# A change to a kernel

A Trainium2 kernel in raw Bass. Each change is traced through the code before it is run; then its result is given, and at the end why.

## The inputs

The reference program's inputs, by name, type and shape:

~~~text
dense_ctx: float32 [512, 16]
ids: int32 [512, 32]
tbl_0: float32 [1000, 128]
tbl_1: float32 [1250, 128]
tbl_2: float32 [1250, 128]
tbl_3: float32 [125000, 128]
tbl_4: float32 [12500, 128]
tbl_5: float32 [1000, 128]
tbl_6: float32 [12500, 128]
tbl_7: float32 [12500, 128]
tbl_8: float32 [12500, 128]
tbl_9: float32 [12500, 128]
tbl_10: float32 [1250, 128]
tbl_11: float32 [1000, 128]
tbl_12: float32 [1000, 128]
tbl_13: float32 [1000, 128]
tbl_14: float32 [1250, 128]
tbl_15: float32 [12500, 128]
tbl_16: float32 [1250, 128]
tbl_17: float32 [1250, 128]
tbl_18: float32 [1250, 128]
tbl_19: float32 [12500, 128]
tbl_20: float32 [12500, 128]
tbl_21: float32 [1000, 128]
tbl_22: float32 [1000, 128]
tbl_23: float32 [1000, 128]
tbl_24: float32 [1250, 128]
tbl_25: float32 [1250, 128]
tbl_26: float32 [1000, 128]
tbl_27: float32 [1000, 128]
tbl_28: float32 [1000, 128]
tbl_29: float32 [1250, 128]
tbl_30: float32 [1250, 128]
tbl_31: float32 [1250, 128]
W_top1: float32 [512, 512]
b_top1: float32 [512]
W_top2: float32 [512, 256]
b_top2: float32 [256]
W_top3: float32 [256, 1]
~~~

## The kernel

This version passes the check below.

~~~python
import concourse.bass as bass
from concourse import mybir
from contextlib import ExitStack
P = 128
B, F, D = 512, 32, 128
ROWS = [1000, 1250, 1250, 125000, 12500, 1000, 12500, 12500, 12500, 12500, 1250, 1000, 1000, 1000,
        1250, 12500, 1250, 1250, 1250, 12500, 12500, 1000, 1000, 1000, 1250, 1250, 1000, 1000,
        1000, 1250, 1250, 1250]
PICK = 14
PICKED = sorted(range(F), key=lambda f: (ROWS[f], f))[:PICK]
GATHERED = [f for f in range(F) if f not in PICKED]
SLOTS = GATHERED + PICKED
GF = len(GATHERED)
KR = [-(-ROWS[f] // P) for f in PICKED]
KRMAX = max(KR)
CHUNK0 = [sum(KR[:t]) for t in range(PICK + 1)]
STEPS = sorted(set(KR))
PIECE = 2
PIECES0 = KR[0] // PIECE
LOW_CUT, HOT_CUT = [4, 4, 2], [3]
def cut(k, sizes):
    at = [0]
    while at[-1] < k:
        at.append(min(k, at[-1] + sizes[min(len(at), len(sizes)) - 1]))
    return list(zip(at[:-1], at[1:]))
LOWS = [cut(KR[0], [PIECE])] + [cut(k, LOW_CUT) for k in KR[1:]]
LOW0 = [sum(len(p) for p in LOWS[:t]) for t in range(PICK + 1)]
BY_ACT = [2, 2, 2, 2, 2, 2, 2, 2, 2, 2, 2, 3, 3, 3]
TWOS = -(-PICK // 2)
ACT0 = [sum(BY_ACT[:t]) for t in range(PICK + 1)]
ACT_K0 = [KR[0] - BY_ACT[0]] + [0] * (PICK - 1)
DVE_K0 = [0] + BY_ACT[1:]
GRP, BLK = 64, 128
GROUPS, BLOCKS = B // GRP, B // BLK
TB, SUB = 4, 32
MORE = GF - 4 * TB
BANKS = 1 + BLK // SUB
NB = BLOCKS * BANKS
TILES = [TB if k % BANKS else MORE for k in range(NB)]
TILE0 = [sum(TILES[:k]) for k in range(NB + 1)]
TURNED = PICK - 1
TABLES_HELD, IDS_HELD, HOT, AWAY, ROWS_HELD = 3, 4, 16, 8, 4
CTX = 16
PAIR_K = 16
PC = F * PAIR_K // P
H1, H2 = 512, 256
N1, N2 = H1 // P, H2 // P
PARTS = [(0, 2), (2, 3), (3, 4)]
def build(nc, row_ids, pick_ids, tables, picked, context, w1, w2, small, y):
    f32, f32r, i32, i16 = mybir.dt.float32, mybir.dt.float32r, mybir.dt.int32, mybir.dt.int16
    ALU = mybir.AluOpType
    ACT = mybir.ActivationFunctionType
    ctx = ExitStack()
    with ctx:
        def sb(name, shape, dt):
            return ctx.enter_context(nc.sbuf_tensor(name, shape, dt))
        def pb(name):
            return ctx.enter_context(nc.psum_tensor(name, [P, B], f32))
        def sem(name):
            return ctx.enter_context(nc.semaphore(name))
        ident = sb("ident", [P, P], f32)
        id_sb = sb("id_sb", [P, 2, TILE0[NB]], i32)
        row_no = sb("row_no", [P, TILE0[NB]], i32)
        rows = sb("rows", [P, ROWS_HELD, TB, D], f32)
        emb = sb("emb", [P, B, F], f32)
        own_row_i = sb("own_row_i", [P, len(STEPS), KRMAX], i32)
        less_row = sb("less_row", [P, len(STEPS), KRMAX], f32)
        pick_id = sb("pick_id", [P, IDS_HELD, B], i16)
        home = sb("home", [P, 2, 2 * F, BLK // 4], f32)
        table = home[:, :, :, :].rearrange("p i c g -> p (i c g)")[:, 0:TABLES_HELD * KRMAX * D].rearrange(
            "p (t n) -> p t n", t=TABLES_HELD)
        high = sb("high", [P, TABLES_HELD, KRMAX * D], f32r)
        low = sb("low", [P, TABLES_HELD, KRMAX * D], f32r)
        onehot = sb("onehot", [P, HOT, B], f32r)
        away = sb("away", [P, AWAY, B], mybir.dt.float16)
        dot_sb = home
        pairs = sb("pairs", [P, BLOCKS, 4, PC, BLK // 4], f32)
        w1_sb = sb("w1_sb", [P, PC, H1], f32)
        w2_sb = sb("w2_sb", [P, N1, H2], f32)
        small_sb = sb("small_sb", [P, N1 + 2 * N2], f32)
        h1 = sb("h1", [P, N1, B], f32)
        h2 = sb("h2", [P, N2, B], f32)
        y_row = sb("y_row", [1, B], f32)
        b1 = small_sb[:, 0:N1]
        b2 = small_sb[:, N1:N1 + N2]
        w3 = small_sb[:, N1 + N2:N1 + 2 * N2]
        turn_ps = [pb(f"turn_ps{i}") for i in range(2)]
        free_ps = [pb(f"free_ps{i}") for i in range(2)]
        two_ps = [ctx.enter_context(nc.psum_tensor(f"two_ps{i}", [P, 2, B], f32)) for i in range(2)]
        pick_ps = [two_ps[(TWOS - 1) % 2][:, i, :] for i in range(2)]
        dot_ps = [free_ps, [two_ps[TWOS % 2][:, i, :] for i in range(2)]]
        own_ps = dot_ps[0][0][:, 0:len(STEPS) * KRMAX].rearrange("p (i k) -> p i k", k=KRMAX)
        h1_ps = [[pick_ps[r % 2][:, BLK * n:BLK * (n + 1)] for n in range(N1)] for r in range(BLOCKS - 1)]
        h1_ps += [[bank[:, 0:BLK] for bank in (turn_ps[0], turn_ps[1], dot_ps[0][1], dot_ps[1][0])]]
        h2_ps = [[dot_ps[0][0][:, 2 * BLK * n:2 * BLK * (n + 1)] for n in range(N2)],
                 [pick_ps[1][:, BLK * n:BLK * (n + 1)] for n in range(N2)],
                 [bank[:, 0:BLK] for bank in (dot_ps[1][1], dot_ps[0][0])]]
        y_ps = [pick_ps[0][0:1, 0:2 * BLK], pick_ps[0][0:1, 2 * BLK:3 * BLK], pick_ps[1][0:1, 0:BLK]]
        last_dot_ps = [dot_ps[1][1], dot_ps[0][1]]
        LAST = BLOCKS - 1
        dot_out = [nc.dram_tensor(f"dot_out{r}", (4, F * (F + 1), BLK // 4), f32).ap() for r in range(BLOCKS)]
        row_ids_in = sem("row_ids_in")
        pick_ids_in = [sem(f"pick_ids_in{t}") for t in range(PICK)]
        piece_in = [sem(f"piece_in{j}") for j in range(PIECES0)]
        table_in = [sem(f"table_in{t}") for t in range(PICK)]
        context_in = sem("context_in")
        weights_in = sem("weights_in")
        rows_in = [sem(f"rows_in{i}") for i in range(ROWS_HELD)]
        stored = sem("stored")
        ident_ready = sem("ident_ready")
        own_rows_made = sem("own_rows_made")
        own_row_ready = sem("own_row_ready")
        less_row_ready = sem("less_row_ready")
        row_no_ready = sem("row_no_ready")
        high_ready = sem("high_ready")
        low_ready = sem("low_ready")
        onehot_dve = sem("onehot_dve")
        away_ready = sem("away_ready")
        onehot_act = sem("onehot_act")
        picked_done = sem("picked_done")
        pick_emb_ready = sem("pick_emb_ready")
        turned = sem("turned")
        emb_ready = sem("emb_ready")
        last_emb_dve = sem("last_emb_dve")
        dots = sem("dots")
        dots_act = sem("dots_act")
        dots_dve = sem("dots_dve")
        dots_stored = [sem(f"dots_stored{r}") for r in range(BLOCKS)]
        pairs_in = [sem(f"pairs_in{r}") for r in range(BLOCKS)]
        h1_done = sem("h1_done")
        h1_act = sem("h1_act")
        h1_dve = sem("h1_dve")
        h2_done = sem("h2_done")
        h2_act = sem("h2_act")
        h2_dve = sem("h2_dve")
        y_done = sem("y_done")
        y_copied = sem("y_copied")
        def width(t):
            return KR[t] * D
        def by_dve(t):
            return CHUNK0[t] - ACT0[t]
        def samples(part):
            r0, r1 = PARTS[part]
            return slice(BLK * r0, BLK * r1)
        def copy_dots(copy, grp, j):
            at = GRP // 4 * (grp % 2) + GRP // 8 * j
            return copy(dot_sb[:, grp // 2 % 2, :, at:at + GRP // 8],
                        dot_ps[grp % 2][j][:, :].rearrange("p (g c) -> p c g", c=2 * F))
        def dots_store(queue, r, s):
            queue.dma_start(dot_out[r][s, 0:F * F, :].rearrange("(a j) g -> a j g", j=F),
                            dot_sb[32 * s:32 * s + 32, r % 2, F * (s % 2):F * (s % 2) + F, :]
                            ).then_inc(dots_stored[r], 16)
        def pairs_load(queue, r, q):
            skewed = dot_out[r].rearrange("s (a x) g -> a s x g", x=F + 1)
            queue.dma_start(pairs[32 * q:32 * q + 32, r, :, :, :].rearrange("a s c g -> a s (c g)"),
                            skewed[:, :, 1 + PC * q:1 + PC * (q + 1), :].rearrange("a s c g -> a s (c g)")
                            ).then_inc(pairs_in[r], 16)
        def copy_last_emb(copy, half):
            out = emb[:, B - SUB:B, 8 * half:8 * half + 8].rearrange("p b (i f) -> p i b f", i=TB // 2)
            return copy(out, turn_ps[(NB - 1 + half) % 2][:, 0:2 * P].rearrange("p (i b f) -> p i b f", i=TB // 2, f=4))
        def copy_last_dots(copy, half):
            at = BLK // 4 - GRP // 8 + GRP // 16 * half
            return copy(dot_sb[:, LAST % 2, :, at:at + GRP // 16],
                        last_dot_ps[half][:, 0:B // 2].rearrange("p (g c) -> p c g", c=2 * F))
        block = ctx.enter_context(nc.Block())
        @block.sync
        def _(sp):
            def ids_load(t):
                if t >= IDS_HELD:
                    sp.wait_ge(onehot_dve, by_dve(t - IDS_HELD + 1))
                    sp.wait_ge(away_ready, ACT0[t - IDS_HELD + 1])
                sp.dma_start(pick_id[:, t % IDS_HELD, :], pick_ids[:, t, :]).then_inc(pick_ids_in[t], 16)
            def table_load(t):
                if t >= TABLES_HELD:
                    sp.wait_ge(low_ready, LOW0[t - TABLES_HELD + 1])
                sp.dma_start(table[:, t % TABLES_HELD, 0:width(t)],
                             picked[P * CHUNK0[t]:P * CHUNK0[t + 1], :].rearrange("(p k) d -> p (k d)", k=KR[t])
                             ).then_inc(table_in[t], 16)
            sp.dma_start(id_sb[:, :, :], row_ids).then_inc(row_ids_in, 16)
            first = picked[0:P * KR[0], :].rearrange("(p k) d -> p (k d)", k=KR[0])
            n = PIECE * D
            for j in range(PIECES0):
                sp.dma_start(table[:, 0, n * j:n * (j + 1)], first[:, n * j:n * (j + 1)]).then_inc(piece_in[j], 16)
            table_load(1)
            for t in range(2, PICK):
                ids_load(t)
                table_load(t)
            for r in range(BLOCKS):
                sp.dma_start(dot_out[r][:, F * F:F * F + CTX, :], context[r]).then_inc(context_in, 16)
            sp.dma_start(small_sb[:, :], small).then_inc(weights_in, 16)
            for c in (0, 2):
                sp.dma_start(w1_sb[:, c:c + 2, :], w1[:, c:c + 2, :]).then_inc(weights_in, 16)
            sp.dma_start(w2_sb[:, :, :], w2.rearrange("(c p) n -> p c n", p=P)).then_inc(weights_in, 16)
            sp.wait_ge(context_in, 16 * BLOCKS)
            def block_out(r):
                sp.wait_ge(dots_act, 2 * r + 2 + (r == LAST))
                sp.wait_ge(dots_dve, 2 * r + 2)
                for s in mine(r):
                    dots_store(sp, r, s)
            def block_in(r):
                sp.wait_ge(dots_stored[r], 64)
                for q in mine(r):
                    pairs_load(sp, r, q)
            def mine(r):
                return range(4 if r == 2 else 2)
            block_out(0)
            block_in(0)
            block_out(1)
            block_in(1)
            block_out(2)
            block_in(2)
            block_out(LAST)
            block_in(LAST)
            sp.wait_ge(y_copied, 2)
            sp.dma_start(y.rearrange("b o -> o b"), y_row[:, :]).then_inc(stored, 16)
            sp.wait_ge(stored, 16)
        @block.gpsimd
        def _(pool):
            for i, k in enumerate(STEPS):
                pool.iota(own_row_i[:, i, 0:k], [[1, k]], base=0, channel_multiplier=k).then_inc(own_rows_made, 1)
            pool.memset(ident[:, :], 0.0).then_inc(ident_ready, 1)
            pool.wait_ge(ident_ready, 1)
            pool.affine_select(out=ident[:, :], in_=ident[:, :], compare_op=ALU.not_equal, fill=1.0,
                               base=0, pattern=[[-1, P]], channel_multiplier=1).then_inc(ident_ready, 1)
            pool.wait_ge(row_no_ready, 1)
            for k in range(NB):
                if k >= ROWS_HELD:
                    pool.wait_ge(turned, k - ROWS_HELD + 1)
                for i in range(TILES[k]):
                    c = TILE0[k] + i
                    pool.indirect_dma_start(
                        rows[:, k % ROWS_HELD, i, :], None, tables,
                        bass.IndirectOffsetOnAxis(ap=row_no[:, c:c + 1], axis=0)
                    ).then_inc(rows_in[k % ROWS_HELD], 16)
        @block.vector
        def _(dve):
            def split_low(t, a, b):
                at = t % TABLES_HELD
                dve.tensor_tensor(low[:, at, a:b], table[:, at, a:b], high[:, at, a:b],
                                  ALU.subtract).then_inc(low_ready, 1)
            def make_onehots(t, k0, k1):
                i, k = STEPS.index(KR[t]), k0
                while k < k1:
                    c = CHUNK0[t] + k
                    n = min(k1 - k, HOT - c % HOT)
                    if c + n > HOT:
                        dve.wait_ge(picked_done, c + n - HOT)
                    ids = pick_id[:, t % IDS_HELD, :].unsqueeze(1).broadcast_to([P, n, B])
                    own = own_ps[:, i, k:k + n].unsqueeze(2).broadcast_to([P, n, B])
                    dve.tensor_tensor(onehot[:, c % HOT:c % HOT + n, :], ids, own, ALU.is_equal).then_inc(onehot_dve, n)
                    k += n
            def relu(out, sums, bias, n):
                return dve.tensor_scalar(out, sums, bias[:, n:n + 1], 0.0, ALU.add, ALU.max)
            def dots_out(grp):
                dve.wait_ge(dots, 2 * grp + 2)
                if grp >= 4:
                    dve.wait_ge(dots_stored[grp // 2 - 2], 64)
                copy_dots(dve.tensor_copy, grp, 1).then_inc(dots_dve, 1)
            dve.wait_ge(own_rows_made, len(STEPS))
            for i, k in enumerate(STEPS):
                dve.tensor_copy(own_ps[:, i, 0:k], own_row_i[:, i, 0:k]).then_inc(own_row_ready, 1)
            dve.wait_ge(row_ids_in, 16)
            dve.tensor_tensor(row_no[:, :], id_sb[:, 0, :], id_sb[:, 1, :].bitcast(f32), ALU.add).then_inc(row_no_ready, 1)
            dve.wait_ge(own_row_ready, len(STEPS))
            for i, k in enumerate(STEPS):
                dve.tensor_scalar(less_row[:, i, 0:k], own_ps[:, i, 0:k], -1.0, None, ALU.mult).then_inc(less_row_ready, 1)
            dve.wait_ge(pick_ids_in[0], 16)
            for j in range(PIECES0):
                make_onehots(0, PIECE * j, min(PIECE * (j + 1), KR[0] - BY_ACT[0]))
                dve.wait_ge(high_ready, j + 1)
                split_low(0, PIECE * D * j, PIECE * D * (j + 1))
            for t in range(1, PICK):
                dve.wait_ge(high_ready, PIECES0 + t)
                if t >= TABLES_HELD:
                    dve.wait_ge(picked_done, CHUNK0[t - TABLES_HELD + 1])
                dve.wait_ge(pick_ids_in[t], 16)
                hots = cut(KR[t] - BY_ACT[t], HOT_CUT)
                for i in range(max(len(hots), len(LOWS[t]))):
                    if i < len(LOWS[t]):
                        split_low(t, D * LOWS[t][i][0], D * LOWS[t][i][1])
                    if i < len(hots):
                        make_onehots(t, DVE_K0[t] + hots[i][0], DVE_K0[t] + hots[i][1])
            def relu1(r):
                dve.wait_ge(h1_done, r + 1)
                for n in range(N1):
                    last = relu(h1[:, n, BLK * r:BLK * (r + 1)], h1_ps[r][n], b1, n)
                last.then_inc(h1_dve, 1)
            for grp in range(GROUPS - 2):
                dots_out(grp)
            relu1(0)
            relu1(1)
            dots_out(GROUPS - 2)
            dve.wait_ge(turned, NB)
            copy_last_emb(dve.tensor_copy, 1).then_inc(last_emb_dve, 1)
            dve.wait_ge(dots, 2 * GROUPS)
            copy_last_dots(dve.tensor_copy, 0).then_inc(dots_dve, 1)
            relu1(2)
            for part in (0, 1):
                dve.wait_ge(h2_done, part + 1)
                for n in range(N2):
                    last = relu(h2[:, n, samples(part)], h2_ps[part][n], b2, n)
                last.then_inc(h2_dve, 1)
            for n in (1, 3):
                dve.wait_ge(h1_done, BLOCKS + n)
                relu(h1[:, n, samples(2)], h1_ps[LAST][n], b1, n).then_inc(h1_dve, 1)
            dve.wait_ge(h2_done, 4)
            relu(h2[:, 1, samples(2)], h2_ps[2][1], b2, 1).then_inc(h2_dve, 1)
        @block.scalar
        def _(act):
            def copy(out, in_):
                return act.activation(out, in_, ACT.Copy)
            def relu(out, sums, bias, n):
                return act.activation(out, sums, ACT.Relu, bias=bias[:, n:n + 1])
            def split_high(t):
                act.wait_ge(table_in[t], 16)
                if t >= TABLES_HELD:
                    act.wait_ge(picked_done, CHUNK0[t - TABLES_HELD + 1])
                at = t % TABLES_HELD
                copy(high[:, at, 0:width(t)], table[:, at, 0:width(t)]).then_inc(high_ready, 1)
            def make_away(t):
                i = STEPS.index(KR[t])
                act.wait_ge(pick_ids_in[t], 16)
                for n in range(BY_ACT[t]):
                    m, k = ACT0[t] + n, ACT_K0[t] + n
                    if m >= AWAY:
                        act.wait_ge(onehot_act, m - AWAY + 1)
                    act.activation(away[:, m % AWAY, :], pick_id[:, t % IDS_HELD, :], ACT.Abs,
                                   bias=less_row[:, i, k:k + 1]).then_inc(away_ready, 1)
            def make_onehots(t):
                for m in range(ACT0[t], ACT0[t + 1]):
                    c = CHUNK0[t] + ACT_K0[t] - ACT0[t] + m
                    act.wait_ge(away_ready, m + 1)
                    if c >= HOT:
                        act.wait_ge(picked_done, c - HOT + 1)
                    act.activation(onehot[:, c % HOT, :], away[:, m % AWAY, :], ACT.Relu, bias=1.0, scale=-1.0
                                   ).then_inc(onehot_act, 1)
            def pick_out(two):
                t0, t1 = 2 * two, min(2 * two + 2, PICK)
                act.wait_ge(picked_done, CHUNK0[t1])
                copy(emb[:, :, GF + t0:GF + t1],
                     two_ps[two % 2][:, 0:t1 - t0, :].rearrange("p t b -> p b t")).then_inc(pick_emb_ready, 1)
            def emb_out(k):
                act.wait_ge(turned, k + 1)
                r, u = divmod(k, BANKS)
                if u == 0:
                    out = emb[:, BLK * r:BLK * (r + 1), 4 * TB:GF]
                    in_ = turn_ps[k % 2][:, 0:MORE * P].rearrange("p (f b) -> p b f", f=MORE)
                else:
                    b0 = BLK * r + SUB * (u - 1)
                    out = emb[:, b0:b0 + SUB, 0:4 * TB].rearrange("p b (i f) -> p i b f", i=TB)
                    in_ = turn_ps[k % 2][:, :].rearrange("p (i b f) -> p i b f", i=TB, f=4)
                copy(out, in_).then_inc(emb_ready, 1)
            def dots_out(grp):
                act.wait_ge(dots, 2 * grp + 1)
                if grp >= 4:
                    act.wait_ge(dots_stored[grp // 2 - 2], 64)
                copy_dots(copy, grp, 0).then_inc(dots_act, 1)
            for t in range(2):
                act.dma_start(pick_id[:, t, :], pick_ids[:, t, :]).then_inc(pick_ids_in[t], 16)
            for j in range(PIECES0):
                act.wait_ge(piece_in[j], 16)
                n = PIECE * D
                copy(high[:, 0, n * j:n * (j + 1)], table[:, 0, n * j:n * (j + 1)]).then_inc(high_ready, 1)
            act.wait_ge(less_row_ready, len(STEPS))
            make_away(0)
            make_onehots(0)
            make_away(1)
            split_high(1)
            make_onehots(1)
            make_away(2)
            split_high(2)
            for t in range(PICK):
                if t + 2 < PICK:
                    make_onehots(t + 2)
                if t % 2 or t == PICK - 1:
                    pick_out(t // 2)
                if t:
                    emb_out(t - 1)
                if t + 3 < PICK:
                    make_away(t + 3)
                    split_high(t + 3)
            def half_out(r):
                act.wait_ge(dots_act, 2 * r + 2)
                act.wait_ge(dots_dve, 2 * r + 2)
                for s in (2, 3):
                    dots_store(act, r, s)
            def half_in(r):
                act.wait_ge(dots_stored[r], 64)
                for q in (2, 3):
                    pairs_load(act, r, q)
            dots_out(0)
            dots_out(1)
            half_out(0)
            emb_out(TURNED)
            dots_out(2)
            dots_out(3)
            half_in(0)
            for k in range(TURNED + 1, NB - 5):
                emb_out(k)
            half_out(1)
            dots_out(4)
            dots_out(5)
            emb_out(NB - 5)
            emb_out(NB - 4)
            half_in(1)
            dots_out(6)
            emb_out(NB - 3)
            emb_out(NB - 2)
            dots_out(7)
            act.wait_ge(turned, NB)
            copy_last_emb(copy, 0).then_inc(emb_ready, 1)
            act.wait_ge(dots, 2 * GROUPS)
            copy_last_dots(copy, 1).then_inc(dots_act, 1)
            act.wait_ge(dots_dve, GROUPS)
            act.wait_ge(dots_act, GROUPS + 1)
            for s in (2, 3):
                dots_store(act, LAST, s)
            act.wait_ge(dots_stored[LAST], 64)
            for q in (2, 3):
                pairs_load(act, LAST, q)
            for n in (0, 2):
                act.wait_ge(h1_done, BLOCKS + n)
                relu(h1[:, n, samples(2)], h1_ps[LAST][n], b1, n).then_inc(h1_act, 1)
            act.wait_ge(y_done, 1)
            copy(y_row[:, 0:3 * BLK].rearrange("p (r g s) -> p r s g", r=3, s=4),
                 pick_ps[0][0:1, 0:3 * BLK].rearrange("p (r s g) -> p r s g", r=3, s=4)).then_inc(y_copied, 1)
            act.wait_ge(h2_done, 3)
            relu(h2[:, 0, samples(2)], h2_ps[2][0], b2, 0).then_inc(h2_act, 1)
            act.wait_ge(y_done, 2)
            copy(y_row[:, 3 * BLK:B].rearrange("p (g s) -> p s g", s=4),
                 y_ps[2].rearrange("p (s g) -> p s g", s=4)).then_inc(y_copied, 1)
        @block.tensor
        def _(pe):
            def pick(t):
                if t >= 4:
                    pe.wait_ge(pick_emb_ready, t // 2 - 1)
                at, out = t % TABLES_HELD, two_ps[t // 2 % 2][:, t % 2, :]
                for k in range(KR[t]):
                    c = CHUNK0[t] + k
                    for i, (first, _) in enumerate(LOWS[t]):
                        if k == first:
                            pe.wait_ge(low_ready, LOW0[t] + i + 1)
                    if 0 <= k - ACT_K0[t] < BY_ACT[t]:
                        pe.wait_ge(onehot_act, ACT0[t] + k - ACT_K0[t] + 1)
                    else:
                        pe.wait_ge(onehot_dve, by_dve(t) + k - DVE_K0[t] + 1)
                    pe.matmul(out, high[:, at, D * k:D * (k + 1)], onehot[:, c % HOT, :],
                              start=(k == 0), stop=False)
                    pe.matmul(out, low[:, at, D * k:D * (k + 1)], onehot[:, c % HOT, :],
                              start=False, stop=(k == KR[t] - 1)).then_inc(picked_done, 1)
            def turn(k):
                pe.wait_ge(rows_in[k % ROWS_HELD], 16 * sum(TILES[k % ROWS_HELD:k + 1:ROWS_HELD]))
                if k >= 2:
                    pe.wait_ge(emb_ready, k - 1)
                if k == NB - 1:
                    pe.wait_ge(emb_ready, k)
                for i in range(TILES[k]):
                    bank, at = k % 2, i
                    if k == NB - 1:
                        bank, at = (k + i // 2) % 2, i % 2
                    last = pe.transpose(turn_ps[bank][:, at * P:(at + 1) * P], rows[:, k % ROWS_HELD, i, :], ident[:, :])
                last.then_inc(turned, 1)
            def dot(grp, j):
                r, half = divmod(2 * grp + j, BANKS - 1)
                pe.wait_ge(emb_ready, BANKS * r + half + 2)
                if grp >= 2:
                    if j == 0:
                        pe.wait_ge(dots_act, grp - 1)
                    else:
                        pe.wait_ge(dots_dve, grp - 1)
                final = grp == GROUPS - 1 and j == 1
                if final:
                    pe.wait_ge(last_emb_dve, 1)
                    pe.wait_ge(dots_dve, grp)
                for i in range(GRP // 4):
                    g, h = divmod(i, 2)
                    b = GRP * grp + GRP // 2 * j + 2 * i
                    e = emb[:, b:b + 2, :].rearrange("p b f -> p (b f)")
                    bank = dot_ps[grp % 2][j]
                    if final:
                        bank, g = last_dot_ps[g // 4], g % 4
                    out = bank[64 * h:64 * h + 64, 64 * g:64 * g + 64]
                    last = pe.matmul(out, e, e, start=True, stop=True, tile_position=(0, 64 * h))
                last.then_inc(dots, 1)
            def dot_group(grp):
                dot(grp, 0)
                dot(grp, 1)
            def sum1(r, n):
                for c in range(PC):
                    last = pe.matmul(h1_ps[r][n], w1_sb[:, c, n * P:(n + 1) * P], pairs[:, r:r + 1, :, c, :],
                                     start=(c == 0), stop=(c == PC - 1))
                return last
            def layer1(r):
                pe.wait_ge(pairs_in[r], 64)
                for n in range(N1):
                    last = sum1(r, n)
                last.then_inc(h1_done, 1)
            def sum2(part, n, c):
                return pe.matmul(h2_ps[part][n], w2_sb[:, c, n * P:(n + 1) * P], h1[:, c, samples(part)],
                                 start=(c == 0), stop=(c == N1 - 1))
            def sum3(part):
                for c in range(N2):
                    last = pe.matmul(y_ps[part], w3[:, c:c + 1], h2[:, c, samples(part)],
                                     start=(c == 0), stop=(c == N2 - 1))
                return last
            pe.wait_ge(ident_ready, 2)
            for t in range(PICK):
                pick(t)
                if t:
                    turn(t - 1)
            pe.wait_ge(pick_emb_ready, TWOS)
            dot_group(0)
            dot_group(1)
            turn(TURNED)
            dot_group(2)
            dot_group(3)
            for k in range(TURNED + 1, NB - 5):
                turn(k)
            dot_group(4)
            dot_group(5)
            turn(NB - 5)
            turn(NB - 4)
            dot(6, 0)
            pe.wait_ge(weights_in, 64)
            layer1(0)
            layer1(1)
            turn(NB - 3)
            turn(NB - 2)
            dot(6, 1)
            dot(7, 0)
            pe.wait_ge(pairs_in[2], 64)
            pe.wait_ge(h1_dve, 1)
            sum1(2, 0)
            turn(NB - 1)
            sum1(2, 1)
            dot(7, 1)
            sum1(2, 2)
            sum1(2, 3).then_inc(h1_done, 1)
            pe.wait_ge(h1_dve, 2)
            pe.wait_ge(dots_act, GROUPS - 1)
            for n in range(N2):
                for c in range(N1):
                    last = sum2(0, n, c)
            last.then_inc(h2_done, 1)
            pe.wait_ge(h1_dve, 3)
            for n in range(N2):
                for c in range(N1):
                    last = sum2(1, n, c)
            last.then_inc(h2_done, 1)
            pe.wait_ge(pairs_in[LAST], 64)
            pe.wait_ge(emb_ready, NB)
            pe.wait_ge(dots_dve, GROUPS)
            pe.wait_ge(dots_act, GROUPS + 1)
            for n in range(N1):
                sum1(LAST, n).then_inc(h1_done, 1)
            pe.wait_ge(h2_dve, 2)
            sum3(0)
            sum3(1).then_inc(y_done, 1)
            for c in range(N1):
                if c % 2:
                    pe.wait_ge(h1_dve, BLOCKS + c // 2)
                else:
                    pe.wait_ge(h1_act, 1 + c // 2)
                for n in range(N2):
                    last = sum2(2, n, c)
                    if c == N1 - 1:
                        last.then_inc(h2_done, 1)
            pe.wait_ge(h2_act, 1)
            pe.wait_ge(h2_dve, 3)
            sum3(2).then_inc(y_done, 1)
def layout(inputs):
    import numpy as np
    ids = np.asarray(inputs["ids"])
    tbl = [np.asarray(inputs[f"tbl_{f}"]) for f in range(F)]
    start = np.cumsum([0] + [ROWS[f] for f in GATHERED])[:GF].astype(np.float32)
    def by_gather(a):
        tiles = []
        for r in range(BLOCKS):
            of = a[BLK * r:BLK * (r + 1)]
            tiles += [of[:, f] for f in range(4 * TB, GF)]
            tiles += [of[SUB * u:SUB * (u + 1), 4 * i:4 * i + 4].reshape(P) for u in range(BLK // SUB) for i in range(TB)]
        return np.stack(tiles, axis=1)
    starts = by_gather(np.broadcast_to(start, (B, GF)))
    row_ids = np.stack([by_gather(ids[:, GATHERED]), starts.view(ids.dtype)], axis=1)
    order = np.arange(B).reshape(BLOCKS, BLK // 4, 4).transpose(0, 2, 1).reshape(B)
    context = np.asarray(inputs["dense_ctx"])[order].T.reshape(CTX, BLOCKS, 4, BLK // 4).transpose(1, 2, 0, 3)
    w_top1 = np.asarray(inputs["W_top1"])
    place = np.zeros((F, F), np.int64)
    iu, ju = np.triu_indices(F, k=1)
    place[iu, ju] = place[ju, iu] = np.arange(len(iu))
    w1 = np.zeros((F, PAIR_K, H1), w_top1.dtype)
    for a in range(F - 1):
        for k in range(PAIR_K):
            i, j = divmod((F + 1) * a + k + 1, F)
            w1[a, k] = w_top1[place[SLOTS[i], SLOTS[j]]]
    w1[F - 1] = w_top1[len(iu):]
    small = np.concatenate([np.asarray(inputs["b_top1"]).reshape(N1, P).T,
                            np.asarray(inputs["b_top2"]).reshape(N2, P).T,
                            np.asarray(inputs["W_top3"]).reshape(N2, P).T], axis=1)
    return {
        "row_ids": np.ascontiguousarray(row_ids),
        "pick_ids": np.ascontiguousarray(np.broadcast_to(
            np.ascontiguousarray(ids[:, PICKED].T).view(np.int16)[:, ::2], (P, PICK, B))),
        "tables": np.concatenate([tbl[f] for f in GATHERED]),
        "picked": np.concatenate([np.pad(tbl[f], ((0, P * k - ROWS[f]), (0, 0))) for f, k in zip(PICKED, KR)]),
        "context": np.ascontiguousarray(context),
        "w1": np.ascontiguousarray(w1.reshape(F, 4, PC, H1).transpose(1, 0, 2, 3).reshape(P, PC, H1)),
        "w2": np.asarray(inputs["W_top2"]),
        "small": np.ascontiguousarray(small),
    }
def kernel(**inputs):
    import concourse.bacc as bacc
    from concourse.bass_utils import run_bass_kernel_spmd
    nc = bacc.Bacc("TRN2", target_bir_lowering=False, num_devices=1)
    arrays = layout(inputs)
    aps = [nc.dram_tensor(n, a.shape, mybir.dt.from_np(a.dtype), kind="ExternalInput").ap()
           for n, a in arrays.items()]
    y = nc.dram_tensor("y", (B, 1), mybir.dt.float32, kind="ExternalOutput").ap()
    build(nc, *aps, y)
    return run_bass_kernel_spmd(nc, [arrays], core_ids=[0]).results[0]["y"]
~~~

## The check

Each version is built for the chip and then run in the instruction-level simulator with its race detector on. The run must end, and the outputs must be finite and agree with the reference within bounds. A version can fail by a data race, a semaphore race, a deadlock, NaN or inf, wrong values, a read of memory that it has not written, or a refusal by the build. The simulator fills memory that was never written with NaN and refuses most reads of bytes that still belong to an earlier tile. The race detector takes semaphore waits and drains, with what follows from them, as order. Queue order serves between TensorE's matmuls and transposes, except in the row-tile case below; on another engine it does not order a compute instruction's write after an earlier compute instruction's read, whatever the distance. It also counts as data races, when nothing orders them, two engines on one PSUM bank and 32-partition quadrant, reads included; two matmuls from different row tiles of one tiling mode into one bank and quadrant; and two Pool instructions in which different Q7 cores both read or both write the same 16 partitions, the cores being counted from each operand's start partition. A wait on an engine's compute instruction covers its earlier compute instructions. Most reads of SBUF or PSUM bytes last written under another tensor's name are refused, padding included.

## Change 1, to the kernel above

~~~diff
--- before.py
+++ after.py
@@ -39,6 +39,7 @@
 TILES = [TB if k % BANKS else MORE for k in range(NB)]
 TILE0 = [sum(TILES[:k]) for k in range(NB + 1)]
 TURNED = PICK - 1
+WARM = 8
 TABLES_HELD, IDS_HELD, HOT, AWAY, ROWS_HELD = 3, 4, 16, 8, 4
 CTX = 16
 PAIR_K = 16
@@ -327,18 +328,24 @@
                     act.activation(away[:, m % AWAY, :], pick_id[:, t % IDS_HELD, :], ACT.Abs,
                                    bias=less_row[:, i, k:k + 1]).then_inc(away_ready, 1)
             def make_onehots(t):
-                for m in range(ACT0[t], ACT0[t + 1]):
+                m = ACT0[t]
+                while m < ACT0[t + 1]:
                     c = CHUNK0[t] + ACT_K0[t] - ACT0[t] + m
-                    act.wait_ge(away_ready, m + 1)
-                    if c >= HOT:
-                        act.wait_ge(picked_done, c - HOT + 1)
-                    act.activation(onehot[:, c % HOT, :], away[:, m % AWAY, :], ACT.Relu, bias=1.0, scale=-1.0
-                                   ).then_inc(onehot_act, 1)
+                    n = min(ACT0[t + 1] - m, HOT - c % HOT, AWAY - m % AWAY)
+                    act.wait_ge(away_ready, m + n)
+                    if c + n > HOT:
+                        act.wait_ge(picked_done, c + n - HOT)
+                    act.activation(onehot[:, c % HOT:c % HOT + n, :], away[:, m % AWAY:m % AWAY + n, :], ACT.Relu,
+                                   bias=1.0, scale=-1.0).then_inc(onehot_act, n)
+                    m += n
             def pick_out(two):
                 t0, t1 = 2 * two, min(2 * two + 2, PICK)
                 act.wait_ge(picked_done, CHUNK0[t1])
                 copy(emb[:, :, GF + t0:GF + t1],
                      two_ps[two % 2][:, 0:t1 - t0, :].rearrange("p t b -> p b t")).then_inc(pick_emb_ready, 1)
+            def pick_one_out(t, b0, b1):
+                act.wait_ge(picked_done, CHUNK0[t + 1])
+                copy(emb[:, b0:b1, GF + t], two_ps[t // 2 % 2][:, t % 2, b0:b1]).then_inc(pick_emb_ready, 1)
             def emb_out(k):
                 act.wait_ge(turned, k + 1)
                 r, u = divmod(k, BANKS)
@@ -372,7 +379,12 @@
             for t in range(PICK):
                 if t + 2 < PICK:
                     make_onehots(t + 2)
-                if t % 2 or t == PICK - 1:
+                if t == PICK - 2:
+                    pick_one_out(t, 0, B)
+                elif t == PICK - 1:
+                    pick_one_out(t, 0, BLK)
+                    pick_one_out(t, BLK, B)
+                elif t % 2:
                     pick_out(t // 2)
                 if t:
                     emb_out(t - 1)
@@ -421,11 +433,11 @@
             for n in (0, 2):
                 act.wait_ge(h1_done, BLOCKS + n)
                 relu(h1[:, n, samples(2)], h1_ps[LAST][n], b1, n).then_inc(h1_act, 1)
+            act.wait_ge(h2_done, 3)
+            relu(h2[:, 0, samples(2)], h2_ps[2][0], b2, 0).then_inc(h2_act, 1)
             act.wait_ge(y_done, 1)
             copy(y_row[:, 0:3 * BLK].rearrange("p (r g s) -> p r s g", r=3, s=4),
                  pick_ps[0][0:1, 0:3 * BLK].rearrange("p (r s g) -> p r s g", r=3, s=4)).then_inc(y_copied, 1)
-            act.wait_ge(h2_done, 3)
-            relu(h2[:, 0, samples(2)], h2_ps[2][0], b2, 0).then_inc(h2_act, 1)
             act.wait_ge(y_done, 2)
             copy(y_row[:, 3 * BLK:B].rearrange("p (g s) -> p s g", s=4),
                  y_ps[2].rearrange("p (s g) -> p s g", s=4)).then_inc(y_copied, 1)
@@ -504,13 +516,16 @@
                                      start=(c == 0), stop=(c == N2 - 1))
                 return last
             pe.wait_ge(ident_ready, 2)
+            for _ in range(WARM):
+                pe.matmul(two_ps[1][:, 0, 0:P], ident[:, :], ident[:, :], start=True, stop=True)
             for t in range(PICK):
                 pick(t)
                 if t:
                     turn(t - 1)
-            pe.wait_ge(pick_emb_ready, TWOS)
+            pe.wait_ge(pick_emb_ready, TWOS + 1)
             dot_group(0)
             dot_group(1)
+            pe.wait_ge(pick_emb_ready, TWOS + 2)
             turn(TURNED)
             dot_group(2)
             dot_group(3)
@@ -547,15 +562,14 @@
                 for c in range(N1):
                     last = sum2(1, n, c)
             last.then_inc(h2_done, 1)
+            pe.wait_ge(h2_dve, 1)
+            sum3(0)
             pe.wait_ge(pairs_in[LAST], 64)
             pe.wait_ge(emb_ready, NB)
             pe.wait_ge(dots_dve, GROUPS)
             pe.wait_ge(dots_act, GROUPS + 1)
             for n in range(N1):
                 sum1(LAST, n).then_inc(h1_done, 1)
-            pe.wait_ge(h2_dve, 2)
-            sum3(0)
-            sum3(1).then_inc(y_done, 1)
             for c in range(N1):
                 if c % 2:
                     pe.wait_ge(h1_dve, BLOCKS + c // 2)
@@ -565,6 +579,8 @@
                     last = sum2(2, n, c)
                     if c == N1 - 1:
                         last.then_inc(h2_done, 1)
+            pe.wait_ge(h2_dve, 2)
+            sum3(1).then_inc(y_done, 1)
             pe.wait_ge(h2_act, 1)
             pe.wait_ge(h2_dve, 3)
             sum3(2).then_inc(y_done, 1)
~~~

### Trace

1. The hunks, in order.
- `WARM = 8`: a new constant.
- ScalarE `make_onehots`: batches `n` slots of `onehot` and `away`; touches `away_ready`, `picked_done`, `onehot_act`.
- `pick_one_out`: copies one `two_ps` bank into one `emb` column and increments `pick_emb_ready`.
- ScalarE loop: t = 12 and 13 use three copies in place of `pick_out(6)`.
- ScalarE tail: the `h2_ps[2][0]` relu moves before the first `y_row` copy.
- TensorE: eight matmuls into `two_ps[1][:, 0, 0:P]`.
- TensorE: waits `pick_emb_ready` 8, later 9.
- TensorE: `sum3(0)` moves earlier, and `sum3(1)` moves after the `sum2(2, ...)` loop.

2. Constants. KR is 8 for eleven tables and 10 for three, so CHUNK0[12] = 98, [13] = 108, [14] = 118. TWOS = 7, so `pick_ps` is `two_ps[0]` and `dot_ps[1]` is `two_ps[1]`. GF = 18, BANKS = 5, NB = 20, TURNED = 13. ACT0[11..14] = 22, 25, 28, 31.

3. Batched `make_onehots`. Do the slices wrap?
- t = 0: c = 6, m = 0, n = 2.
- t = 2: c = 16, m = 4, n = 2, wait `picked_done` 2.
- t = 11: c = 88, m = 22, n = min(3, 8, 2) = 2; then m = 24, c = 90, n = 1.
- t = 12: c = 98, m = 25, n = 3, slots 2..4, wait `picked_done` 85.
- t = 13: c = 108, m = 28, n = min(3, 4, 4) = 3, wait 95.

Slot c + n − 1 last held chunk c + n − 17, whose matmuls bring `picked_done` to c + n − 16. The wait equals that number. For t = 13 the value 95 lies in table 11, and ScalarE made its own onehots of that table earlier, so no cycle forms through them.

4. `onehot_act` now jumps by n. TensorE waits `ACT0[t] + k - ACT_K0[t] + 1`, for t = 12 the values 26, 27, 28, all met by the one increment from 25 to 28. `make_away` waits `m - AWAY + 1`: for t = 13 that is 21, 22, 23, and the values reached are 20, 22, 24. Only ScalarE increments this semaphore, and the Trainium skill, "PSUM — Partial Sum Buffer", states that ScalarE's queue is strict FIFO. Each wait is therefore first met by one definite instruction, the one that read the slot.

5. Warm-up matmuls. `ident` is read after `pe.wait_ge(ident_ready, 2)`. The operands are fp32 [128, 128] in SBUF and the output is 128 fp32 columns in one bank. Who else is on `two_ps[1][:, 0]`? VectorE's early writes go to `own_ps`, which is `free_ps[0]`. The next writer is `pick(2)` with `start=(k == 0)`, in TensorE queue order, over all 512 columns. The first reader, `pick_out(1)`, waits `picked_done` 32.

6. `pick_emb_ready`. `pick_out(0..5)` give 1..6, `pick_one_out(12, 0, B)` gives 7, and the two copies for t = 13 give 8 and 9. `pick(12)` and `pick(13)` still wait 5, which covers `pick_out(4)`, the previous reader of `two_ps[0]`. Does the copy for t = 12 collide with `pick(13)`? Each `[:, i, :]` is 512 × 4 = 2048 bytes, one bank. The copy reads `two_ps[0][:, 0]` after `picked_done` 108, while `pick(13)` writes `two_ps[0][:, 1]`, a different bank.

7. `dot_group(0)` and `dot_group(1)` after the wait for 8. They read `emb` samples b = 0..63 and 64..127, all 32 columns. Value 8 covers column 31 for samples 0..127 and every earlier column. The third copy writes `emb[:, 128:512, 31]`, elements from 128 × 32 + 31 upward, above the last element read, 4095. `dot_group(1)` writes both banks of `two_ps[1]`, last read by `pick_out(5)` at value 6. Samples from 128 are first read in `dot_group(2)`, behind `pe.wait_ge(pick_emb_ready, TWOS + 2)`. That wait also precedes `layer1(0)` and `layer1(1)`, which rewrite `pick_ps`. The third copy waits only `picked_done` 118, so 9 is reached.

8. `sum3(0)` early. It reads `h2[:, c, 0:256]`, covered by `h2_dve` 1, and writes `pick_ps[0][0:1, 0:256]`. The last reader of that bank is `relu1(2)` on `h1_ps[2]`, and `pe.wait_ge(h1_dve, 3)` stands earlier. VectorE may now be reading `h2_ps[1]`, which is `pick_ps[1]`, another bank. `h2_dve` 1 needs only `h2_done` 1, already issued.

9. The removed `pe.wait_ge(h2_dve, 2)` stood before the `sum2(2, n, c)` loop. That loop writes `h2_ps[2]`: n = 0 into `dot_ps[1][1]`, n = 1 into `dot_ps[0][0]`. The second bank is `h2_ps[0]`, read by VectorE's part 0 relus. Is that read still ordered? `pe.wait_ge(h2_dve, 1)` is an increment on the last of those relus and precedes the loop. `dot_ps[1][1]` was last read by `copy_last_dots(dve.tensor_copy, 0)`, covered by `dots_dve` 8. Part 1's bank `pick_ps[1]` is rewritten only by `sum3(2)`, behind `h2_dve` 3.

10. The four `sum1(LAST, n)` write `turn_ps[0]`, `turn_ps[1]`, `dot_ps[0][1]` and `dot_ps[1][0]`. Their waits are unchanged and none of these banks is touched by the moved lines. The inputs `h1[:, c, 384:512]` keep their waits: `h1_act` 1, `h1_dve` 4, `h1_act` 2, `h1_dve` 5.

11. Written bits in `pick_ps[0]`. `sum3(0)` finishes its two-matmul group before `sum3(1)` starts. That page of the Trainium skill says the first matmul of a group clears bits, not data, so columns 0..255 survive the start of `sum3(1)` into columns 256..383. No other matmul writes this bank between them, and ScalarE reads it only after `y_done` 1.

12. The tail order. `h2_done` 3 comes from `sum2(2, 0, 3)` and 4 from `sum2(2, 1, 3)`. ScalarE waits 3 and reads `dot_ps[1][1]`, while TensorE writes `dot_ps[0][0]` and then `pick_ps[0]`. TensorE runs `sum3(1)` after `h2_dve` 2, giving `y_done` 1, and then waits `h2_act` 1. The moved relu supplies it and needs only `h2_done` 3. Is there a cycle? ScalarE's `y_done` 1 wait now follows the relu, and `sum3(1)` needs nothing further from ScalarE. The first `y_row` copy reads `pick_ps[0]` while `sum3(2)` writes `pick_ps[1]`. `y_done` 1 sits on the last `sum3(1)` matmul and so covers `sum3(0)`.

13. Weighing. Every changed wait covers the access it guards, no bank is shared by two engines without a wait, and no cycle appears. The riskiest new access is `sum2(2, 1, 0)` overwriting `dot_ps[0][0]` without the old `h2_dve` 2 wait, closed by `pe.wait_ge(h2_dve, 1)`. Next is the late write of `emb[:, 128:512, 31]`, closed by `pe.wait_ge(pick_emb_ready, TWOS + 2)`. The version is expected to pass.

Verdict before the run: it passes the check (chance of passing: 85 in 100).

### Result

The version passed the check. It also gave the right result on a Trainium2 chip.

## Why change 1 passed

A near version failed with a data race:

~~~text
PsumBankConflict: PSUM bank conflict (core 0): Activation READ(two_ps0) and the earlier DVE READ(two_ps0) both use PSUM bank 5, partitions 0-31, and nothing orders them: the earlier instruction is DVE instruction #73 and engine Activation is only synchronized with DVE instructions through #72.
Prior Instruction I-548 : DVE TensorCopy wait:S[picked_done]>=118 out=[dt.float32@emb_set+4127:[[16384, 128], [32, 384]]] in=[dt.float32@two_ps0_set+640:[[1024, 128], [1, 384]]]  update:S[last_pick_dve]++1
[cut]
~~~

From that version to this one:

~~~diff
--- before.py
+++ after.py
@@ -122,5 +122,4 @@
         pick_emb_ready = sem("pick_emb_ready")
         turned = sem("turned")
-        last_pick_dve = sem("last_pick_dve")
         emb_ready = sem("emb_ready")
         last_emb_dve = sem("last_emb_dve")
@@ -288,7 +287,4 @@
                     last = relu(h1[:, n, BLK * r:BLK * (r + 1)], h1_ps[r][n], b1, n)
                 last.then_inc(h1_dve, 1)
-            dve.wait_ge(picked_done, CHUNK0[PICK])
-            dve.tensor_copy(emb[:, BLK:B, GF + PICK - 1], two_ps[(PICK - 1) // 2 % 2][:, (PICK - 1) % 2, BLK:B]
-                            ).then_inc(last_pick_dve, 1)
             for grp in range(GROUPS - 2):
                 dots_out(grp)
@@ -384,6 +380,9 @@
                 if t + 2 < PICK:
                     make_onehots(t + 2)
-                if t >= PICK - 2:
-                    pick_one_out(t, 0, B if t < PICK - 1 else BLK)
+                if t == PICK - 2:
+                    pick_one_out(t, 0, B)
+                elif t == PICK - 1:
+                    pick_one_out(t, 0, BLK)
+                    pick_one_out(t, BLK, B)
                 elif t % 2:
                     pick_out(t // 2)
@@ -527,5 +526,5 @@
             dot_group(0)
             dot_group(1)
-            pe.wait_ge(last_pick_dve, 1)
+            pe.wait_ge(pick_emb_ready, TWOS + 2)
             turn(TURNED)
             dot_group(2)
~~~

The weakest place is the evacuation of the last picked table, which sits in `two_ps[0][:, 1]`, one bank of 512 × 4 = 2048 bytes, and is read in two pieces.

The near version gave the second piece to VectorE: `dve.tensor_copy(emb[:, BLK:B, GF + PICK - 1], ...)`. Its offsets match the message: 128 × 32 + 31 = 4127 in `emb`, 512 + 128 = 640 in `two_ps0`. It waited only on `picked_done` 118. ScalarE's read, likely `pick_one_out` for samples 0..127, waits on the same value, so nothing ordered the two engines on bank 5.

The rule comes from the message and agrees with the Trainium skill, "PSUM — Partial Sum Buffer": two engines on one bank and quadrant collide, even when both read and the columns are disjoint.

This version issues `pick_one_out(t, 0, BLK)` and `pick_one_out(t, BLK, B)` both on ScalarE, so one engine reads the bank. The six `pick_out` copies bring `pick_emb_ready` to 6, the three new copies to 7, 8 and 9. `pe.wait_ge(pick_emb_ready, TWOS + 2)` waits for 9 before `dot_group(2)` reads samples from 128 and before `layer1(1)` rewrites that bank.

The trace in hindsight. Steps 6 and 7 decided it: they counted `pick_emb_ready` to 7, 8 and 9, placed the copy for t = 12 on its bank, and closed the late write of `emb[:, 128:512, 31]` with the wait for 9. Step 6 tested only the copy for t = 12, against the write of `pick(13)`, and did not state that both pieces for t = 13 share one bank and are safe because one engine reads them; the near version's message shows that point. The pass settles the batched `onehot_act` increments of step 4 and the removed `h2_dve` 2 wait of step 9.

To carry over. When the copy out of one PSUM bank is split into column pieces, check that all pieces run on one engine or that a semaphore orders the engines, since disjoint columns and read-only access do not prevent the conflict. Recount the semaphore values that the extra copies add for every later wait.
